# A change to a kernel

A Trainium2 kernel in raw Bass. Each change is traced through the code before it is run; then its result is given, and at the end why.

## The inputs

The reference program's inputs, by name, type and shape:

~~~text
x: float32 [8, 256, 512]
ctx_2048: float32 [8, 256, 512]
mask_BxS2_bk0: bool [8, 256]
L0_xattn_q_w: float32 [512, 512]
L0_xattn_q_b: float32 [512]
L0_xattn_k_w: float32 [512, 512]
L0_xattn_k_b: float32 [512]
L0_xattn_v_w: float32 [512, 512]
L0_xattn_v_b: float32 [512]
L0_xattn_k_img_w: float32 [512, 512]
L0_xattn_k_img_b: float32 [512]
L0_xattn_v_img_w: float32 [512, 512]
L0_xattn_v_img_b: float32 [512]
L0_xattn_o_w: float32 [512, 512]
L0_xattn_o_b: float32 [512]
L0_xattn_norm_q_w: float32 [512]
L0_xattn_norm_k_w: float32 [512]
L0_xattn_norm_k_img_w: float32 [512]
L0_ffn_gate_weight: float32 [64, 512]
L0_ffn_w_gate: float32 [64, 512, 192]
L0_ffn_w_up: float32 [64, 512, 192]
L0_ffn_w_down: float32 [64, 192, 512]
L1_ffn_gate_w: float32 [1408, 512]
L1_ffn_up_w: float32 [1408, 512]
L1_ffn_down_w: float32 [512, 1408]
L1_ffn_gate_s: float32 [1408]
L1_ffn_up_s: float32 [1408]
L1_ffn_down_s: float32 [512]
~~~

## The kernel

This version passes the check below. Parts that the changes do not touch are left out, as marked.

~~~python
from contextlib import ExitStack
import numpy as np
import concourse.bass as bass
from concourse import mybir
F32 = mybir.dt.float32
F32R = mybir.dt.float32r
F16 = mybir.dt.float16
I32 = mybir.dt.int32
U32 = mybir.dt.uint32
U8 = mybir.dt.uint8
ALU = mybir.AluOpType
ACT = mybir.ActivationFunctionType
AX = mybir.AxisListType
P = 128
B, S, D = 8, 256, 512
T = B * S
NT = T // P
TPB = S // P
# ... lines 19 to 21 left out
E, K, I = 64, 8, 192
NBLK = T * K // P + E
GB = 4
# ... lines 25 to 28 left out
F, FC = 1408, 1408 // P
# ... lines 30 to 32 left out
class Steps:
    def __init__(self, nc, ctx, name, names, lag=4):
        self.sem, self.names, self.lag, self.at = ctx.enter_context(nc.semaphore(name)), names, lag, 0
# ... lines 36 to 43 left out
    def wait(self, eng, unit, name):
        eng.wait_ge(self.sem, self.value(unit, name))
def apart(eng, sem):
    eng.sem_inc(sem, 1)
class Chain:
    def __init__(self, nc, ctx, name, eng=None):
        self.sem, self.n, self.eng = ctx.enter_context(nc.semaphore(name)), 0, eng
# ... lines 51 to 54 left out
def project(nc, x_in, xT_in, ctxT_in, wT_in, rows_in, X, qT, kT, V, ident, scratch, spare_row):
# ... lines 56 to 58 left out
    with ExitStack() as ctx:
        sb = lambda name, shape, dt=F32: ctx.enter_context(nc.sbuf_tensor(name, shape, dt))
        ps = lambda name, shape, dt=F32: ctx.enter_context(nc.psum_tensor(name, shape, dt))
        sem = lambda name: ctx.enter_context(nc.semaphore(name))
# ... lines 63 to 77 left out
        s_rows, s_o, s_id, s_mean_w, s_eps, s_apart = sem("p_rows"), sem("p_o"), sem("p_id"), sem("p_mean_w"), sem("p_eps"), sem("p_apart")
# ... lines 79 to 93 left out
        def _(eng):
# ... lines 95 to 117 left out
            eng.dma_start(three, rows_in[0:3, :].unsqueeze(0).to_broadcast([P, 3, D])).then_inc(s_rows, 16)
            context(1)
            eng.dma_start(two[:, :, :], rows_in[3:5, :].unsqueeze(0).to_broadcast([P, 2, D])).then_inc(s_rows, 16)
            tokens(0)
            residual(0)
            eng.dma_start(o_row, rows_in[5:6, :].to_broadcast([P, D])).then_inc(s_o, 16)
# ... lines 124 to 132 left out
        def _(eng):
# ... lines 134 to 142 left out
            eng.wait_ge(s_o, 16)
            for t in tiles:
# ... lines 145 to 148 left out
                eng.tensor_tensor(X[:, t, :], X[:, t, :], o_row, ALU.add)
        @block.tensor
        def _(eng):
            for x in (peK, peV, peQ, peKT, peQT):
                x.start(eng)
            def products(psum, high, low, w, first, ready):
                for c in range(DC):
                    if first:
# ... lines 157 to 279 left out
        def _(eng):
# ... lines 281 to 297 left out
            def k_bias(t):
                peK.wait(eng, t, "k")
                dveK.done(eng.tensor_tensor(pk[:, :], pk[:, :], k_row, ALU.add), "kb")
# ... lines 301 to 303 left out
            def v_bias(t):
                peV.wait(eng, t, "v")
                dveV.done(eng.tensor_tensor(V[:, t, :], pv[:, :], v_row, ALU.add), "vb")
            def q_scaled(t):
                peQ.wait(eng, t, "q")
                poolR.wait(eng, tile[t], "rstd")
                dveQ.done(eng.scalar_tensor_tensor(pq[t % 2][:, :], pq[t % 2][:, :], rstd[:, tile[t]:tile[t] + 1], q_row, ALU.mult, ALU.add), "qb")
# ... lines 311 to 316 left out
            def moments(t):
                eng.wait_ge(s_x[t // 4], 16)
                apart(eng, s_apart)
# ... lines 320 to 322 left out
                apart(eng, s_apart)
# ... lines 324 to 363 left out
    return [s_qw, s_mean, s_centred, s_high, s_low, s_mean_w, s_eps, s_id, s_o, s_rows] + [x.sem for x in (peK, peV, peQ, peKT, peQT, dveC, dveX, dveV, dveK, dveQ, dveS, actC, actX, actK, actQ, actKT, actQT, poolR)]
def attend(nc, a, used_up, qT, kT, V, Wraw, Wo, ident, y_dram, ffn_gu, ffn_d):
    GH, PAIR, UNITS = range(HG), 2, B * DC
# ... lines 367 to 370 left out
    with ExitStack() as ctx:
# ... lines 372 to 374 left out
        prob = sb("prob", [P, BUFS, PAIR, TPB, S])
        probT = sb("probT", [P, 2, HG, TPB, S])
        pS = [ps(f"pS{i}", [P, PAIR, TPB, S]) for i in range(2)]
        pT = [ps(f"pT{j}", [P, TPB, S]) for j in range(PAIR)]
        pO = [ps(f"pO{j}", [P, S]) for j in range(2)]
        peS, peO = Steps(nc, ctx, "a_peS", ["S"]), Steps(nc, ctx, "a_peO", ["O"])
# ... lines 381 to 391 left out
        def _(eng):
# ... lines 393 to 395 left out
            rest = y_dram.rearrange("(n p) d -> n p d", p=P)[T * K // P:NBLK]
            eng.wait_ge(s_zero, 1)
            for n in range(NBLK - T * K // P):
# ... lines 399 to 403 left out
            eng.wait_ge(s_rest, 16 * (NBLK - T * K // P))
# ... lines 405 to 411 left out
        def _(eng):
            for x in (peS, peT, peO):
                x.start(eng)
            def scores(s):
                u, x, b, g = place_of(s)
                actE.wait(eng, s - 2, "E")
                for h in range(TPB):
                    for i in range(PAIR):
                        rows = bass.ts(x * PAIR + i, HD)
                        m = eng.matmul(pS[s % 2][:, i, h, :], qT[rows, g, b * S + h * P:b * S + (h + 1) * P], kT[rows, g, bass.ts(b, S)],
                                       start=True, stop=True)
                peS.done(m, "S")
# ... lines 424 to 442 left out
            for s in slots:
                if s < SLOTS:
                    scores(s)
# ... lines 446 to 450 left out
        def _(eng):
            for x in (dveM, dveR, dveT):
                x.start(eng)
            for s in slots:
                if s < SLOTS:
                    peS.wait(eng, s, "S")
# ... lines 457 to 473 left out
        def _(eng):
            for x in (actE, actT, actO):
                x.start(eng)
            for s in slots:
# ... lines 478 to 495 left out
                if s % PAIRS == 0 and 0 <= s // PAIRS - 3 < UNITS:
                    u = s // PAIRS - 3
                    peO.wait(eng, u, "O")
                    actO.done(eng.activation(qT[:, u % DC, bass.ts(u // DC, S)], pO[u % 2][:, :], ACT.Copy), "O")
        @block.gpsimd
        def _(eng):
            poolN.start(eng)
            eng.memset(zero[:, :], 0.0).then_inc(s_zero, 1)
            for s in range(SLOTS):
                dveR.wait(eng, s, "R")
                for i in range(PAIR):
                    w = prob[:, s % BUFS, i, :, :]
                    poolN.done(eng.tensor_tensor(w, w, inv[:, s % BUFS, i, :].unsqueeze(2).to_broadcast([P, TPB, S]), ALU.mult), f"N{i}")
# ... lines 509 to 512 left out
def by_unit(eng, one, n, unroll, peel):
    assert (n - peel) % unroll == 0 and peel % unroll == 0
    with eng.Fori(0, (n - peel) // unroll) as i:
        for u in range(unroll):
            one(i * unroll + u, u, lambda k: True)
    for t in range(n - peel, n):
        one(t, t % unroll, lambda k, t=t: t + k < n)
def route(nc, a, h_dram, X, qT, Wo, L, mask16, cum16, m8, ident):
    tiles, HBUF = range(NT), 4
    THREE = ((0, 0), (0, 1), (1, 0))
    with ExitStack() as ctx:
        sb = lambda name, shape, dt=F32: ctx.enter_context(nc.sbuf_tensor(name, shape, dt))
        ps = lambda name, shape, dt=F32: ctx.enter_context(nc.psum_tensor(name, shape, dt))
        sem = lambda name: ctx.enter_context(nc.semaphore(name))
# ... lines 527 to 532 left out
        s_r, s_h, s_half, s_apart = sem("r_r"), [sem(f"r_h{i}") for i in range(HBUF)], sem("r_half"), sem("r_apart")
# ... lines 534 to 536 left out
        dveB = Steps(nc, ctx, "r_dveB", ["l", "top", "rest", "mask", "cum"])
# ... lines 538 to 618 left out
        def _(eng):
# ... lines 620 to 625 left out
            def residual(t):
                peO.wait(eng, t, "o")
                dveX.done(eng.tensor_tensor(X[:, t, :], po[t % 2][:, :], X[:, t, :], ALU.add), "x")
                dveX.wait(eng, t, "x")
                apart(eng, s_apart)
# ... lines 631 to 641 left out
            def best(t):
                dveB.wait(eng, t, "l")
                apart(eng, s_apart)
                dveB.done(eng.max(m8[:, t, :], L[:, t, :]), "top")
            def others(t):
                dveB.wait(eng, t, "top")
                apart(eng, s_apart)
                dveB.done(eng.match_replace(rest[:, :], m8[:, t, :], L[:, t, :], -3e38), "rest")
            def chosen(t):
                dveB.wait(eng, t, "rest")
                dveB.done(eng.tensor_tensor(mask16[:, t, :], L[:, t, :], rest[:, :], ALU.not_equal), "mask")
            def counted(t):
                dveB.wait(eng, t, "mask")
                if t == 0:
                    dveB.done(eng.tensor_copy(cum16[:, 0, :], mask16[:, 0, :]), "cum")
                else:
                    dveB.done(eng.tensor_tensor(cum16[:, t, :], cum16[:, t - 1, :], mask16[:, t, :], ALU.add), "cum")
# ... lines 659 to 674 left out
def place(nc, a, W, Wgu, ffn_gu, s_ffn, L, mask16, cum16, m8, slot8, w8, blk_tok, endb, blk_tab, tab_dram):
    ROUND = 1.5 * 2.0 ** 23
    with ExitStack() as ctx:
        sb = lambda name, shape, dt=F32: ctx.enter_context(nc.sbuf_tensor(name, shape, dt))
        ps = lambda name, shape, dt=F32: ctx.enter_context(nc.psum_tensor(name, shape, dt))
        sem = lambda name: ctx.enter_context(nc.semaphore(name))
        before, ones16 = sb("before", [P, P], F16), sb("ones16", [P, P], F16)
        nblk, one_e, end, first16 = sb("nblk", [P, E]), sb("one_e", [P, E]), sb("end", [P, E]), sb("first16", [P, E], F16)
        key, key8 = sb("key", [P, NT, E]), sb("key8", [P, NT, K])
        slot_f, blk_f, row_f, step = [sb(n, [P, NT, K]) for n in ("slot_f", "blk_f", "row_f", "step")]
        it_i, it_row, it_blk = sb("it_i", [P, NTAB + 1], I32), sb("it_row", [P, P], F16), sb("it_blk", [P, NTAB + 1], F16)
        tok_i, tok_half = sb("tok_i", [P, NT], I32), sb("tok_half", [P, NT])
        hotr, hotb = sb("hotr", [P, 2, K, P], F16), sb("hotb", [P, 2, K, NTAB + 1], F16)
        b_i, b_f, be, tab = sb("b_i", [P, 2], I32), sb("b_f", [P, 2, 2]), sb("be", [P, 2, 2]), sb("tab", [P, 2, 2], I32)
        new, le = sb("new", [P, 2]), sb("le", [P, 4, E])
        e8, total, winv = sb("e8", [P, NT, K]), sb("total", [P, NT]), sb("winv", [P, NT])
# ... lines 691 to 693 left out
        found = [sb(f"found{n}", [P, NT, K]) for n in range(2)]
# ... lines 695 to 700 left out
        s_tab, s_tab2, s_apart = sem("l_tab"), sem("l_tab2"), sem("l_apart")
# ... lines 702 to 704 left out
        def _(eng):
# ... lines 706 to 723 left out
            eng.tensor_tensor(marked[:, :, :], mask16[:, :, :], order[:, :].unsqueeze(1).to_broadcast([P, NT, E]), ALU.mult).then_inc(s_mark, 1)
        @block.tensor
        def _(eng):
# ... lines 727 to 734 left out
            for i in range(2):
                eng.matmul(prank[i][:, :], ones16[:, :], first16[:, :].unsqueeze(1).to_broadcast([P, 8, E]),
                           start=False, stop=True).then_inc(s_slot, 1)
            for t in range(NT):
                dveH.wait(eng, t, "hot")
                actH.wait(eng, t, "hot")
                for k in range(K):
                    m = eng.matmul(plist[:, :], hotr[:, t % 2, k, :], hotb[:, t % 2, k, :], start=t == 0 and k == 0, stop=t == NT - 1 and k == K - 1)
                peL.done(m, "list")
        @block.scalar
        def _(eng):
# ... lines 746 to 753 left out
            for t in range(NT):
                peL.wait(eng, t - 2, "list")
                for k in range(K - STEPS(t)):
# ... lines 757 to 772 left out
        def _(eng):
            dveH.start(eng)
            link = Chain(nc, ctx, "l_dvec", eng)
            eng.tensor_tensor(e8[:, :, :], m8[:, :, :], m8[:, :, 0:1].to_broadcast([P, NT, K]), ALU.subtract)
            eng.tensor_tensor(L[:, :, :], L[:, :, :], m8[:, :, 0:1].to_broadcast([P, NT, E]), ALU.subtract).then_inc(s_sub, 1)
# ... lines 778 to 780 left out
            link(eng.tensor_scalar(nblk[:, :], nblk[:, :], (P - 1) / 2, 1.0 / P, ALU.add, ALU.mult))
            link(eng.tensor_scalar(nblk[:, :], nblk[:, :], ROUND, -ROUND, ALU.add, ALU.add))
            link(eng.tensor_tensor_scan(end[:, :], one_e[:, :], nblk[:, :], 0.0, ALU.mult, ALU.add))
            eng.tensor_tensor(first16[:, :], end[:, :], nblk[:, :], ALU.subtract).then_inc(s_first, 1)
            eng.tensor_copy(endb[:, :], end[:, :])
            for i in range(2):
                eng.wait_ge(s_slot, i + 1)
                half = slice(i * 8, i * 8 + 8)
                link(eng.scalar_tensor_tensor(key[:, half, :], prank[i][:, :].rearrange("p (t e) -> p t e", e=E), SLOT_TOP, mask16[:, half, :], ALU.add, ALU.mult))
# ... lines 790 to 792 left out
            link(eng.tensor_scalar(slot_f[:, :, :], key8[:, :, :], -1.0, SLOT_TOP, ALU.mult, ALU.add))
            link(eng.tensor_scalar(blk_f[:, :, :], slot_f[:, :, :], -(P - 1) / 2, 1.0 / P, ALU.add, ALU.mult))
            link(eng.tensor_scalar(blk_f[:, :, :], blk_f[:, :, :], ROUND, -ROUND, ALU.add, ALU.add))
            eng.tensor_scalar(step[:, :, :], blk_f[:, :, :], -1.0, -0.5, ALU.mult, ALU.add).then_inc(s_step, 1)
            link(eng.scalar_tensor_tensor(row_f[:, :, :], blk_f[:, :, :], -float(P), slot_f[:, :, :], ALU.mult, ALU.add))
            eng.wait_ge(s_iota, 1)
            link(eng.tensor_tensor(le[:, :, :], end[:, :].unsqueeze(1).to_broadcast([P, 4, E]),
                                   b_f[:, :, :].rearrange("p i v -> p (i v)").unsqueeze(2).to_broadcast([P, 4, E]), ALU.is_le))
# ... lines 801 to 816 left out
            def with_experts():
                eng.wait_ge(s_mark, 1)
                link(eng.tensor_tensor(both[:, :, :], part[:, :, :], marked[:, :, :], ALU.add))
# ... lines 820 to 831 left out
            def weighted():
                link(eng.tensor_tensor(bits[0][:, :, :], bits[0][:, :, :], bits[1][:, :, :], ALU.bitwise_or))
                link(eng.tensor_tensor(w8[:, :, :], bits[0][:, :, :].bitcast(F32), winv[:, :].unsqueeze(2).to_broadcast([P, NT, K]), ALU.mult))
            for t in range(NT):
                peL.wait(eng, t - 2, "list")
                for k in range(K):
                    eng.tensor_scalar(hotr[:, t % 2, k, :], it_row[:, :], row_f[:, t, k:k + 1], tok_half[:, t:t + 1], ALU.is_equal, ALU.mult)
                for k in range(K - STEPS(t), K):
# ... lines 840 to 861 left out
class ExpertWeights:
    def __init__(self, nc, ctx, both, a):
        sb = lambda name, shape, dt=F32: ctx.enter_context(nc.sbuf_tensor(name, shape, dt))
        sem = lambda name: both.enter_context(nc.semaphore(name))
# ... lines 866 to 894 left out
    def raw_free(self, eng, n, s_apart):
        for low in (self.s_low_gu, self.s_low_d):
            eng.wait_ge(low, n + 1)
            apart(eng, s_apart)
    def ready_d(self, eng, n):
        eng.wait_ge(self.s_low_d, n + 1)
def used_groups(eng, endb):
    end = eng.value_load(endb[0:1, E - 1:E], min_val=T * K // P, max_val=NBLK)
    return eng.snap((end + GB - 1) // GB, min_val=T * K // P // GB, max_val=NBLK // GB)
def each_group(eng, begin, groups, one):
    least, four = T * K // P // GB, 4
    if begin < least:
        with eng.Fori(begin, least) as i:
            one(i)
    with eng.Fori(0, (NBLK // GB - least) // four) as n:
        first = eng.snap(n * four + least, min_val=least, max_val=NBLK // GB - four)
        with eng.If(first < groups):
            with eng.Fori(0, four) as j:
                i = eng.snap(first + j, min_val=least, max_val=NBLK // GB - 1)
                with eng.If(i < groups):
                    one(i)
# ... lines 916 to 918 left out
    eng.wait_ge(s_root, 1)
    link(eng.reciprocal(lnp[:, :, 0], lnp[:, :, 0]))
    link(eng.scalar_tensor_tensor(lnp[:, :, 1], mv[:, :, 0], -1.0, lnp[:, :, 0], ALU.mult, ALU.mult))
def experts(nc, block, ctx, h_dram, y_dram, W, Wgu, ffn_d, X, slot8, w8, spares, low_bits, s_ffn, s_over, blk_tok, endb, blk_tab, ident):
    with ExitStack() as held_here:
        sb = lambda name, shape, dt=F32: held_here.enter_context(nc.sbuf_tensor(name, shape, dt))
        ps = lambda name, shape, dt=F32: held_here.enter_context(nc.psum_tensor(name, shape, dt))
        sem = lambda name: ctx.enter_context(nc.semaphore(name))
        idx = [sb(f"idx{n}", [P, GB], U32) for n in range(2)]
        identr, s_identr = sb("identr", [P, P], F32R), sem("m_identr")
        hidTl = sb("hidTl", [P, 2, P], F32R)
        xg, xT = sb("xg", [P, GB, D], F32R), [sb(f"bxT{h}", [P, 2, DC, P], F32R) for h in "hl"]
        act_g, hid, hidTm, y = sb("act_g", [P, 2, I]), sb("hid", [P, 2, I]), sb("hidTm", [P, 2, 2, P], F32R), sb("y", [P, 2, D])
        px, pg, ph, py = [[ps(f"m_{n}{i}", [P, D]) for i in range(2)] for n in ("x", "g", "h", "y")]
        s_g, s_apart = [sem(f"m_g{u}") for u in range(GB)], sem("m_apart")
        s_y, s_clear = [sem(f"m_y{u}") for u in range(2)], sem("m_clear")
        held = spares[:, :, :].rearrange("p i (n d) -> p (i n) d", d=D)
        rounds = [range(WORDS * r, min(WORDS * (r + 1), FC)) for r in range(len(WORDS_AT))]
        s_words, dveD = [sem(f"m_words{r}") for r in range(len(rounds))], Steps(nc, ctx, "m_dveD", ["words"])
        peX, peG = Steps(nc, ctx, "m_peX", ["xT"]), Steps(nc, ctx, "m_peG", ["g"])
        peH, peY = Steps(nc, ctx, "m_peH", ["hT"]), Steps(nc, ctx, "m_peY", ["y"])
        dveX, dveH, dveT = Steps(nc, ctx, "m_dveX", ["xTl"]), Steps(nc, ctx, "m_dveH", ["h"]), Steps(nc, ctx, "m_dveT", ["hTc", "hTl"])
        actX, actS = Steps(nc, ctx, "m_actX", ["xTh"]), Steps(nc, ctx, "m_actS", ["silu"])
        actT, actY = Steps(nc, ctx, "m_actT", ["hTh"]), Steps(nc, ctx, "m_actY", ["y"])
# ... lines 943 to 949 stand in the diff
        def entry(eng, b):
            e = eng.value_load(blk_tab[0:1, bass.ds((b + 2) * 2, 1)], min_val=0, max_val=E - 1)
            return e, eng.snap(e % NWB, min_val=0, max_val=NWB - 1)
        def begun(eng, b, most=E - NWB):
            return eng.value_load(blk_tab[0:1, bass.ds((b + 2) * 2 + 1, 1)], min_val=0, max_val=most)
        def split_next(eng, e, first, part):
            with eng.If(e > 0):
                n = e + (NWB - 1)
                peY.wait(eng, first - 1, "y")
                part(eng, n, n % NWB)
        @block.sync
        def _(eng):
            def one(b, u):
                e = begun(eng, b)
                actY.wait(eng, b, "y")
                eng.dma_start(y_dram[bass.ts(b, P), :], y[:, u % 2, :]).then_inc(s_y[u % 2], 16)
                with eng.If(e > 0):
                    with eng.If(e < E - NWB):
                        W.landed(eng, W.s_landing[NWB], e + 1)
                        with eng.If(e < E - NWB - 1):
                            W.raw_free(eng, e + 1, s_apart)
                            W.load(eng, begun(eng, b, E - NWB - 2) + (NWB + 1), (e + 1) % NWB, W.s_landing[NWB])
            def stores(i):
                for u in range(GB):
                    one(i * GB + u, u)
# ... lines 975 to 978 left out
            W.raw_free(eng, 0, s_apart)
            W.load(eng, NWB, 0, W.s_landing[NWB])
            W.landed(eng, W.s_landing[NWB], 1)
            W.raw_free(eng, 1, s_apart)
# ... lines 983 to 999 left out
        def _(eng):
# ... lines 1001 to 1003 left out
            def gather(i, u, half):
# ... lines 1005 to 1007 left out
                apart(eng, s_apart)
# ... lines 1009 to 1016 left out
            ends = [eng.value_load(endb[0:1, E - K + k:E - K + k + 1], min_val=E - K + k + 1, max_val=NBLK) for k in early]
# ... lines 1018 to 1022 left out
            least, four = T * K // P // GB, 4
# ... lines 1024 to 1026 left out
            with eng.Fori(0, (NBLK // GB - least) // four) as n:
                first = eng.snap(n * four + least, min_val=least, max_val=NBLK // GB - four)
                with eng.If(first < groups):
                    with eng.Fori(0, four // 2) as j:
                        for half in range(2):
                            i = eng.snap(first + j * 2 + half, min_val=least, max_val=NBLK // GB - 1)
# ... lines 1033 to 1036 left out
            for k in early:
                eng.wait_ge(s_y[0], (ends[k] + 1) // 2 * 16 + 16)
                eng.wait_ge(s_y[1], ends[k] // 2 * 16 + 16)
                apart(eng, s_apart)
                for i in firsts:
                    n = k * TPB + i
                    if n >= AHEAD:
                        eng.wait_ge(s_early[n % AHEAD], n // AHEAD * 16)
# ... lines 1045 to 1047 left out
                    apart(eng, s_apart)
                    eng.indirect_dma_start(raw_rows[n % len(raw_rows)], None, y_dram, bass.IndirectOffsetOnAxis(ap=slot8[:, i, k:k + 1], axis=0)).then_inc(s_early[n % AHEAD], 16)
# ... lines 1050 to 1052 left out
        def _(eng):
# ... lines 1054 to 1095 left out
            def one(i, u, before, following):
                b = i * GB + u
                needed = needs(b + 1, following[0])
                turn(b + 2, (u + 2) % GB, i + 1 + (u + 2) // GB)
                gate_up(b + 1, (u + 1) % GB, *following, needed)
                after = entry(eng, b + 2)
                turn_hidden(b, u)
                if before is not None:
                    down(b - 1, (u - 1) % GB, *before)
                return after
            kept = [(eng.alloc_register(f"m_e{n}"), eng.alloc_register(f"m_buf{n}")) for n in range(3)]
            def group(i, before, this, following):
                for u in range(GB):
                    after = one(i, u, before, following)
# ... lines 1110 to 1118 left out
            down(eng.snap(used * GB - 1, min_val=T * K // P - 1, max_val=NBLK - 1), GB - 1, *taken()[0])
        @block.vector
        def _(eng):
# ... lines 1122 to 1156 left out
            def one(b, u, before, first):
                turned(b + 2, u + 2)
                if first and u == 0:
                    W.low_gu(eng, 2, 2)
                e = begun(eng, b - 1)
                split_next(eng, before, b - 2, W.low_d)
                split_next(eng, e, b - 1, W.low_gu)
                hidden(b + 1, u + 1)
                lows(b, u)
                if first and u == 0:
                    W.low_d(eng, 2, 2)
                return e
            def blocks(i, first):
                before = begun(eng, i * GB - 2)
                for u in range(GB):
                    before = one(i * GB + u, u, before, first)
# ... lines 1173 to 1199 left out
            for k in early:
                for i in firsts:
                    n = k * TPB + i
                    eng.wait_ge(s_early[n % AHEAD], (n // AHEAD + 1) * 16)
                    if k > 0:
                        dveE.wait(eng, 0, f"k{k - 1}_{i}")
                    dveE.done(eng.scalar_tensor_tensor(X[:, i, :], raw_rows[n % len(raw_rows)], w8[:, i, k:k + 1], X[:, i, :], ALU.mult, ALU.add), f"k{k}_{i}")
        @block.scalar
        def _(eng):
# ... lines 1209 to 1228 left out
            def one(i, u, before, first):
                b = i * GB + u
                turned(b + 2, u + 2)
                if first and u == 0:
                    W.high_gu(eng, 2, 2)
                    W.high_d(eng, 2, 2)
                e = begun(eng, b - 1)
                split_next(eng, before, b - 2, W.high_d)
                split_next(eng, e, b - 1, W.high_gu)
                silu(b + 1, u + 1)
                highs(b, u)
                if not (first and u == 0):
                    out(b - 1, (u - 1) % GB, None if first and u < 3 else i * 32 + (u + 1) // 2 * 16)
                return e
# ... lines 1243 to 1248 left out
            def group(i, first):
                before = begun(eng, i * GB - 2)
                for u in range(GB):
                    before = one(i, u, before, first)
            group(0, True)
            each_group(eng, 1, used, lambda i: group(i, False))
            last = eng.snap(used * GB - 1, min_val=T * K // P - 1, max_val=NBLK - 1)
            out(last, GB - 1, eng.snap(used * 32, min_val=T * K // P * 8, max_val=NBLK * 8))
        return dveE
def finish(nc, block, ctx, a, out, y_dram, X, spares, spare, slot8, w8, Wgu, ffn_d, low_bits, s_ffn, s_over, added, ident):
    TI, fs, GUB = range(TPB), range(FC), 3
    downs = [(i, f) for i in TI for f in fs]
    TURN_AT = FC + 5
    ADDS = {0: 2, 1: 3, 2: 2, 3: 1, 4: 1, 8: 1}
    GATHERS = {1: 1, 2: 2, 3: 1, 4: 1, 5: 1, 6: 1, 7: 1}
    GATHERS_2, GATHERS_3 = {0: 2, 1: 2, 2: 2, 3: 1}, {4: 1, 5: 1, 6: 1, 7: 1, 8: 1, 9: 1, 10: 2}
    with ExitStack() as held_here:
        sb = lambda name, shape, dt=F32: held_here.enter_context(nc.sbuf_tensor(name, shape, dt))
        ps = lambda name, shape, dt=F32: held_here.enter_context(nc.psum_tensor(name, shape, dt))
        sem = lambda name: ctx.enter_context(nc.semaphore(name))
        Wdn = sb("ffn_d", [P, FC, D], F32R)
        hT = [sb(f"hT_{h}", [P, FC, S], F32R) for h in ("high", "low")]
        G = sb("G", [P, TPB, K, D])
        memT, mem = sb("memT_sb", [P, DC, S]), sb("mem_sb", [P, TPB, D])
        open8, neg, valid = sb("mask_b", [P, B, S], U8), sb("neg", [P, S]), sb("valid", [P, B])
        stats, mv, lnp = sb("n_stats", [P, TPB, 6]), sb("n_mv", [P, TPB, 2]), sb("n_lnp", [P, TPB, 2])
        stats4, mv4, lnp4 = sb("n_stats4", [P, TPB, 6]), sb("n_mv4", [P, TPB, 2]), sb("n_lnp4", [P, TPB, 2])
        xn = spare[0].rearrange("p (i d) -> p i d", i=TPB)
        x3T = spare[1].rearrange("p (i c n) -> p i c n", i=TPB, c=DC)
        x4T = [sb(f"x4T_{h}", [P, DC, S], F32R) for h in ("high", "low")]
        score, nmax, tot, inv = sb("score", [P, TPB, S]), sb("nmax", [P, TPB, 2]), sb("mtot", [P, TPB]), sb("minv", [P, TPB])
        pr, prT = sb("mp", [P, TPB, S]), sb("mpT", [P, TPB, TPB, P])
        gs, us, ds_ = sb("gate_s", [P, FC]), sb("up_s", [P, FC]), sb("down_s", [P, D])
        gl, hid, o = sb("gl", [P, 2, S]), sb("f_hid", [P, 2, S]), sb("f_o", [P, TPB, D])
        ones, minus_half = sb("f_ones", [P, 1]), sb("minus_half", [P, TPB])
        odd_f, odd, exact = sb("odd_f", [P, D]), sb("odd", [P, 1]), sb("exact", [1, 1], I32)
        px, py = [[ps(f"f_{n}{i}", [P, D]) for i in range(2)] for n in ("x", "y")]
# ... lines 1286 to 1292 stand in the diff
        poolR, poolR4 = Steps(nc, ctx, "f_poolR", ["eps", "rstd"]), Steps(nc, ctx, "f_poolR4", ["eps4", "rstd4"])
        peC = Steps(nc, ctx, "f_peC", each("x3T", "s", "pT", "r", "x4T"))
        peG, peY = Steps(nc, ctx, "f_peG", [f"g{f}" for f in fs]), Steps(nc, ctx, "f_peY", each("y"))
        dveA = Steps(nc, ctx, "f_dveA", [f"k{k}_{i}" for k in range(K) for i in TI] + each("st", "mv") + ["shift"])
        dveC = Steps(nc, ctx, "f_dveC", ["neg"] + each("sc", "max", "nmax", "inv", "invv", "x", "st4", "mv4") + ["shift4"] + each("x4Tl"))
        dveH = Steps(nc, ctx, "f_dveH", [f"h{f}" for f in fs])
        dveY = Steps(nc, ctx, "f_dveY", [n for i in TI for n in (f"s{i}", f"o{i}")])
# ... lines 1300 to 1306 stand in the diff
            one(B - 1, False, False)
        @block.sync
# ... lines 1309 to 1319 stand in the diff
            added.wait(eng, 0, f"k{K - 1}_{TPB - 1}")
# ... lines 1321 to 1330 stand in the diff
                    eng.dma_start(out[bass.ts(b * TPB + i, P), :], o[:, i, :]).then_inc(s_o[i], 16)
            by_batch(eng, one)
            for s in s_o:
                eng.wait_ge(s, 16 * (B + 1))
        @block.gpsimd
        def _(eng):
            for x in (poolH, poolR, poolR4):
                x.start(eng)
            places = [(i, k) for k in range(K) for i in TI]
            def gather(b, which):
                for i, k in which:
                    if b > 1:
                        dveA.wait(eng, b - 1, f"k{k}_{i}")
                        apart(eng, s_apart)
                    t = b * TPB + i
                    eng.indirect_dma_start(G[:, i, k, :], None, y_dram,
                                           bass.IndirectOffsetOnAxis(ap=slot8[:, t, k:k + 1], axis=0)).then_inc(s_g[i][k], 16)
            def low(b, f):
                actH.wait(eng, b, f"h{f}")
                poolH.done(eng.tensor_tensor(hT[1][:, f, :], hid[:, f % 2, :], hT[0][:, f, :].bitcast(F32), ALU.subtract), f"l{f}")
            def deviations(b, step, written, tag, m, ln):
                written.wait(eng, b, f"mv{tag}{TPB - 1}")
                apart(eng, s_apart)
                step.done(eng.tensor_scalar_add(ln[:, :, 0], m[:, :, 1], LN_EPS), "eps" + tag)
                step.wait(eng, b, "eps" + tag)
                step.done(eng.tensor_tensor(ln[:, :, 0], ln[:, :, 0], minus_half[:, :], ALU.pow), "rstd" + tag)
            def deviations_a(b):
                deviations(b, poolR, dveA, "", mv, lnp)
            def deviations_4(b):
                deviations(b, poolR4, dveC, "4", mv4, lnp4)
            eng.wait_ge(s_over, 1)
            Chain(nc, ctx, "f_poolc", eng)(eng.memset(minus_half[:, :], -0.5))
            gather(1, places[:3])
            deviations_a(0)
            gather(1, places[3:])
            gather(2, places[:4])
            deviations_4(0)
            gather(2, places[4:9])
            deviations_a(1)
            for b in range(B):
                n, of_2, beside = 0, 9, GATHERS if b > 0 else GATHERS_3
                for f in fs:
                    low(b, f)
# ... lines 1374 to 1380 stand in the diff
                        n += beside.get(f, 0)
                if b < B - 3:
                    gather(b + 3, places[n:n + 4])
                if b < B - 2:
                    deviations_a(b + 2)
                if b < B - 3:
                    gather(b + 3, places[n + 4:])
        @block.tensor
        def _(eng):
            for x in (peC, peG, peY):
                x.start(eng)
            def turn(b, step, ready):
                for i in TI:
                    actC.wait(eng, b, f"{ready}{i}")
                    if step == "x3T":
                        dveC.wait(eng, b - 1, f"x4Tl{i}")
                    else:
                        dveC.wait(eng, b, f"x{i}")
                    for c in range(DC):
# ... lines 1400 to 1406 stand in the diff
                    for c in range(DC):
                        m = eng.matmul(psc[:, i, :], x3T[:, i, c, :], memT[:, c, :], start=c == 0, stop=c == DC - 1)
                    peC.done(m, f"s{i}")
            def turn_probs(b):
                for i in TI:
                    actC.wait(eng, b, f"e{i}")
                    for kt in range(TPB):
                        m = eng.transpose(ppT[:, i, bass.ts(kt, P)], pr[:, i, bass.ts(kt, P)], ident[:, :])
# ... lines 1415 to 1420 stand in the diff
                    peC.done(m, f"r{i}")
            eng.wait_ge(s_over, 1)
            turn(0, "x3T", "n")
            scores(0)
            eng.wait_ge(s_odd, 1)
            eng.matmul(py[0][0:1, 0:1], odd[:, :], ones[:, :], start=True, stop=True).then_inc(s_sum, 1)
            turn_probs(0)
            read(0)
            eng.wait_ge(s_exact, 1)
            apart(eng, s_apart)
            all_exact = eng.value_load(exact[0:1, 0:1], min_val=0, max_val=1)
            turn(0, "x4T", "n4_")
            def gate_up(b, more, way, late):
                beside = {1: lambda: turn(b + 1, "x3T", "n"), 2: lambda: scores(b + 1), 4: lambda: turn_probs(b + 1), 6: lambda: read(b + 1)}
                for f in fs:
                    if more and f - late in beside:
                        beside[f - late]()
                    if f < GUB:
                        dveH.wait(eng, b - 1, f"h{[x for x in fs if x % GUB == f][-1]}")
                    else:
                        dveH.wait(eng, b, f"h{f - GUB}")
                    for n in range(2):
                        for c in range(DC):
                            for part, x in enumerate(x4T):
                                m = eng.matmul(pgu[f % GUB][:, bass.ts(n, S)], Wgu[:, n, c, bass.ts(f, P)].bitcast(way), x[:, c, :].bitcast(way),
                                               start=c == 0 and part == 0, stop=c == DC - 1 and part == 1)
                    peG.done(m, f"g{f}")
            def down(b, more, way):
                eng.wait_ge(s_ffn, 32)
                for at, (i, f) in enumerate(downs):
                    if more and at == TURN_AT:
                        turn(b + 1, "x4T", "n4_")
                    if f == 0:
                        dveY.wait(eng, b - 1, f"s{i}")
                    if i == 0:
                        poolH.wait(eng, b, f"l{f}")
                    for part, h in enumerate(hT):
                        m = eng.matmul(py[i][:, :], h[:, f, bass.ts(i, P)].bitcast(way), Wdn[:, f, :].bitcast(way),
                                       start=f == 0 and part == 0, stop=f == FC - 1 and part == 1)
                    if f == FC - 1:
                        peY.done(m, f"y{i}")
            def one(b, more, way, late=0):
                dveC.wait(eng, b, f"x4Tl{TPB - 1}")
                apart(eng, s_apart)
# ... lines 1465 to 1471 stand in the diff
            at = [x.at for x in (peC, peG, peY)]
            with eng.If(all_exact > 0):
                batches(F32R)
            for x, n in zip((peC, peG, peY), at):
                x.at = n
            with eng.If(all_exact < 1):
                batches(F32)
        @block.vector
        def _(eng):
            for x in (dveA, dveC, dveH, dveY):
                x.start(eng)
            link = Chain(nc, ctx, "f_link", eng)
            eng.wait_ge(s_over, 1)
            link(eng.memset(ones[:, :], 1.0))
            def add_expert(b, i, k):
                t = b * TPB + i
                if k > 0:
                    dveA.wait(eng, b, f"k{k - 1}_{i}")
                eng.wait_ge(s_g[i][k], b * 16)
                dveA.done(eng.scalar_tensor_tensor(X[:, t, :], G[:, i, k, :], w8[:, t, k:k + 1], X[:, t, :], ALU.mult, ALU.add), f"k{k}_{i}")
            def moments(b, step, tag, last, written, st, m):
                for i in TI:
                    if last:
                        written.wait(eng, b, last.format(i))
                    apart(eng, s_apart)
                    step.done(eng.bn_stats(st[:, i, :], X[:, b * TPB + i, :]), f"st{tag}{i}")
                for i in TI:
                    step.wait(eng, b, f"st{tag}{i}")
                    apart(eng, s_apart)
# ... lines 1501 to 1504 left out
            def moments_a(b):
                moments(b, dveA, "", f"k{K - 1}_{{}}", dveA, stats, mv)
            def scales_a(b):
                scales(b, dveA, poolR, "", mv, lnp)
            def negatives(b):
                dveC.wait(eng, b - 1, f"sc{TPB - 1}")
                dveC.done(eng.tensor_scalar(neg[:, :], open8[:, b, :], 1.0, 1e30, ALU.subtract, ALU.mult), "neg")
            def maxima(b):
                dveC.wait(eng, b, "neg")
                peC.wait(eng, b, f"s{TPB - 1}")
                for i in TI:
                    actC.wait(eng, b - 1, f"e{i}")
                    dveC.done(eng.scalar_tensor_tensor(score[:, i, :], psc[:, i, :], D ** -0.5, neg[:, :], ALU.mult, ALU.add), f"sc{i}")
                for i in TI:
                    dveC.wait(eng, b, f"sc{i}")
                    dveC.done(eng.tensor_reduce(nmax[:, i, 0:1], score[:, i, :], axis=AX.X, op=ALU.max), f"max{i}")
                for i in TI:
                    dveC.wait(eng, b, f"max{i}")
                    dveC.done(eng.tensor_scalar_mul(nmax[:, i, 1:2], nmax[:, i, 0:1], -1.0), f"nmax{i}")
            def inverses(b):
                for i in TI:
                    actC.wait(eng, b, f"e{i}")
                    dveC.done(eng.reciprocal(inv[:, i:i + 1], tot[:, i:i + 1]), f"inv{i}")
                for i in TI:
                    dveC.wait(eng, b, f"inv{i}")
                    dveC.done(eng.tensor_tensor(inv[:, i:i + 1], inv[:, i:i + 1], valid[:, bass.ds(b, 1)], ALU.mult), f"invv{i}")
            def add_read(b):
                for i in TI:
# ... lines 1533 to 1535 left out
                    dveC.done(eng.scalar_tensor_tensor(X[:, t, :], px[i][:, :], inv[:, i:i + 1], X[:, t, :], ALU.mult, ALU.add), f"x{i}")
# ... lines 1537 to 1543 left out
            def low(b):
                for i in TI:
# ... lines 1546 to 1549 left out
            def store(b, i):
                peY.wait(eng, b, f"y{i}")
                eng.wait_ge(s_o[i], (b + 1) * 16)
                dveY.done(eng.tensor_tensor(o[:, i, :], py[i][:, :], ds_[:, :], ALU.mult), f"s{i}")
                dveY.wait(eng, b, f"s{i}")
                dveY.done(eng.tensor_tensor(o[:, i, :], o[:, i, :], X[:, b * TPB + i, :], ALU.add), f"o{i}")
            def find_odd():
                link(eng.tensor_scalar(low_bits[:, :], low_bits[:, :], LOW_BITS, None, ALU.bitwise_and))
                link(eng.tensor_copy(odd_f[:, :], low_bits[:, :]))
                link(eng.tensor_reduce(odd[:, :], odd_f[:, :], axis=AX.X, op=ALU.max))
                eng.sem_inc(s_odd, 1)
            def find_exact():
                eng.wait_ge(s_sum, 1)
                link(eng.tensor_scalar(exact[:, :], py[0][0:1, 0:1], 0.0, None, ALU.is_equal))
                eng.sem_inc(s_exact, 1)
            adds = [(i, k) for k in range(K) for i in TI]
            def add(b, which):
                for i, k in which:
                    add_expert(b, i, k)
            for i in TI:
                added.wait(eng, 0, f"k{K - 1}_{i}")
            eng.sem_inc(dveA.sem, TPB * K)
            dveA.at = TPB * K
            moments_a(0)
            scales_a(0)
            eng.wait_ge(s_m, 16)
# ... lines 1576 to 1591 stand in the diff
            def one(b, more, more2, late=0):
                beside = {0: negatives, 1: maxima, 5: read_in, 6: moments_4, 8: scales_4}
                n = 0
                for f in fs:
                    actG.wait(eng, b, f"g{f}")
                    if f < 2:
                        poolH.wait(eng, b - 1, f"l{FC - 2 + (f + 1) % 2}")
                    else:
                        poolH.wait(eng, b, f"l{f - 2}")
                    dveH.done(eng.scalar_tensor_tensor(hid[:, f % 2, :], pgu[f % GUB][:, S:2 * S], us[:, f:f + 1], gl[:, f % 2, :],
                                                       ALU.mult, ALU.mult), f"h{f}")
                    if more and f - late in beside:
                        beside[f - late](b + 1)
                    if more2:
                        add(b + 2, adds[n:n + ADDS.get(f, 0)])
                        n += ADDS.get(f, 0)
                if more2:
                    add(b + 2, adds[n:])
                    moments_a(b + 2)
                store(b, 0)
                if more:
                    low(b + 1)
                if more2:
                    scales_a(b + 2)
                store(b, 1)
            by_batch(eng, one)
        @block.scalar
        def _(eng):
# ... lines 1620 to 1622 left out
            def norm(b, written, tag, ln, step):
                written.wait(eng, b, "shift" + tag)
                for i in TI:
# ... lines 1626 to 1629 left out
                    apart(eng, s_apart)
# ... lines 1631 to 1633 left out
            def turned_3(b):
                for i in TI:
# ... lines 1636 to 1638 left out
            def exps(b):
                for i in TI:
# ... lines 1641 to 1644 left out
            def turned_probs(b):
                peC.wait(eng, b, f"pT{TPB - 1}")
                for i in TI:
# ... lines 1648 to 1651 left out
            def high_4(b):
                for i in TI:
# ... lines 1654 to 1661 left out
            def one(b, more, more2, late=0):
                beside = {0: turned_3, 1: exps, 3: turned_probs}
                for f in fs:
                    peG.wait(eng, b, f"g{f}")
                    if f < 2:
                        dveH.wait(eng, b - 1, f"h{FC - 2 + f}")
                    else:
                        dveH.wait(eng, b, f"h{f - 2}")
                    actG.done(eng.activation(gl[:, f % 2, :], pgu[f % GUB][:, 0:S], ACT.Silu, scale=gs[:, f:f + 1]), f"g{f}")
                    if f > 0:
                        high(b, f - 1)
                    if late and f == 0:
                        norm_3(1)
                    if more and f - late in beside:
                        beside[f - late](b + 1)
                high(b, FC - 1)
                if more:
                    norm_4(b + 1)
                    high_4(b + 1)
                if more2:
                    norm_3(b + 2)
            by_batch(eng, one)
def build(nc, a, out):
    h_dram = nc.dram_tensor("h_rows", (T, D), F32).ap()
    y_dram = nc.dram_tensor("y_rows", (NBLK * P, D), F32).ap()
    tab_dram = nc.dram_tensor("block_table", (NTAB, 2), I32).ap()
    ffn_gu, ffn_d = nc.dram_tensor("ffn_gu_words", (P, 2 * DC * F), F32).ap(), nc.dram_tensor("ffn_d_words", (P, FC * D), F32).ap()
    with ExitStack() as ctx:
        sb = lambda name, shape, dt=F32, ctx=ctx: ctx.enter_context(nc.sbuf_tensor(name, shape, dt))
        X, ident = sb("X", [P, NT, D]), sb("ident", [P, P])
        slot8, w8 = sb("slot8", [P, NT, K], U32), sb("w8", [P, NT, K])
# ... lines 1693 to 1698 left out
        m8 = low_bits[:, 0:NT * K].bitcast(F32).rearrange("p (t k) -> p t k", t=NT)
        with ExitStack() as first:
            qT, kT, V = sb("qT", [P, DC, T], ctx=first), sb("kT", [P, DC, T], ctx=first), sb("V", [P, NT, D], ctx=first)
            used_up = project(nc, a["x"], a["xT"], a["ctxT"], a["attn_wT"], a["rows"], X, qT, kT, V, ident, spares, low_bits[:, :].bitcast(F32))
            Wraw, Wo = sb("wo_raw", [P, DC, D], ctx=first), [sb(f"wo_{h}", [P, DC, D], F32R, ctx=first) for h in ("high", "low")]
# ... lines 1704 to 1706 left out
        s_ffn = ctx.enter_context(nc.semaphore("s_ffn"))
        both = ctx.enter_context(ExitStack())
        s_over = ctx.enter_context(nc.semaphore("s_over"))
        with ExitStack() as moe:
            W = ExpertWeights(nc, moe, both, a)
            place(nc, a, W, Wgu, ffn_gu, s_ffn, L, mask16, cum16, m8, slot8, w8, blk_tok, endb, blk_tab, tab_dram)
            block = both.enter_context(nc.Block())
            added = experts(nc, block, both, h_dram, y_dram, W, Wgu, ffn_d, X, slot8, w8, spares, low_bits, s_ffn, s_over, blk_tok, endb, blk_tab, ident)
        finish(nc, block, both, a, out, y_dram, X, spares, spare, slot8, w8, Wgu, ffn_d, low_bits, s_ffn, s_over, added, ident)
def lay_out(i):
# ... lines 1717 to 1719 left out
    mem = f["ctx_2048"].reshape(B, S, DC, P)
    down = f["L0_ffn_w_down"]
    gu = np.concatenate([f["L0_ffn_w_gate"], f["L0_ffn_w_up"]], axis=2)
    return {
# ... lines 1724 to 1731 left out
        "memT": np.ascontiguousarray(mem.transpose(3, 0, 2, 1)),
        "mem": chunks(f["ctx_2048"].reshape(T, D)),
        "mask": f["mask_BxS2_bk0"],
# ... lines 1735 to 1741 left out
def kernel(**inputs):
# ... lines 1743 to 1750 left out
    return got.results[0]["out"].reshape(B, S, D)
~~~

## The check

Each version is built for the chip and then run in the instruction-level simulator with its race detector on. The run must end, and the outputs must be finite and agree with the reference within bounds. A version can fail by a data race, a semaphore race, a deadlock, NaN or inf, wrong values, a read of memory that it has not written, or a refusal by the build. The simulator fills memory that was never written with NaN and refuses most reads of bytes that still belong to an earlier tile. The race detector takes semaphore waits and drains, with what follows from them, as order. Queue order serves between TensorE's matmuls and transposes, except in the row-tile case below; on another engine it does not order a compute instruction's write after an earlier compute instruction's read, whatever the distance. It also counts as data races, when nothing orders them, two engines on one PSUM bank and 32-partition quadrant, reads included; two matmuls from different row tiles of one tiling mode into one bank and quadrant; and two Pool instructions in which different Q7 cores both read or both write the same 16 partitions, the cores being counted from each operand's start partition. A wait on an engine's compute instruction covers its earlier compute instructions. Most reads of SBUF or PSUM bytes last written under another tensor's name are refused, padding included.

## Change 1, to the kernel above

~~~diff
--- before.py
+++ after.py
@@ -943,7 +943,7 @@
         poolI = Steps(nc, ctx, "m_poolI", ["idx"])
         firsts, early = range(TPB), range(K)
         raw_rows = [W.raw_gu[:, :, :].rearrange("p c f -> p (c f)")[:, bass.ts(n, D)] for n in range(NWB * DC * 2 * I // D)] + [W.raw_d[:, n, :] for n in range(NWB * 2)]
-        AHEAD = 3
+        AHEAD = 4
         s_early, dveE = [sem(f"m_early{n}") for n in range(AHEAD)], Steps(nc, ctx, "m_dveE", [f"k{k}_{i}" for k in early for i in firsts])
         dveB = Steps(nc, ctx, "m_dveB", ["bits"])
         THREE = ((0, 0), (0, 1), (1, 0))
@@ -1286,7 +1286,7 @@
         pgu, psc = [ps(f"f_g{i}", [P, D]) for i in range(GUB)], ps("f_sc", [P, TPB, S])
         ppT = px[0][:, :].rearrange("p (i n) -> p i n", i=TPB)
         s_g, s_m, s_s, s_apart = [[sem(f"f_g{i}_{k}") for k in range(K)] for i in TI], sem("f_m"), sem("f_s"), sem("f_apart")
-        s_mem, s_o = sem("f_mem"), [sem(f"f_o{i}") for i in TI]
+        s_memT, s_mem, s_o = sem("f_memT"), sem("f_mem"), [sem(f"f_o{i}") for i in TI]
         s_odd, s_sum, s_exact = sem("f_odd"), sem("f_sum"), sem("f_exact")
         each = lambda *names: [f"{n}{i}" for n in names for i in TI]
         poolH = Steps(nc, ctx, "f_poolH", [f"l{f}" for f in fs])
@@ -1300,7 +1300,7 @@
         actC = Steps(nc, ctx, "f_actC", each("n", "x3T", "e", "pT") + each("n4_", "x4Th"))
         actG, actH = Steps(nc, ctx, "f_actG", [f"g{f}" for f in fs]), Steps(nc, ctx, "f_actH", [f"h{f}" for f in fs])
         def by_batch(eng, one):
-            one(0, True, True, 1)
+            one(0, True, True, 2)
             with eng.Fori(1, B - 2) as b:
                 one(b, True, True)
             one(B - 2, True, False)
@@ -1309,11 +1309,15 @@
         def _(eng):
             for s in s_o:
                 eng.sem_inc(s, 16)
+            def load_T(b):
+                eng.dma_start(memT[:, :, :], a["memT"][:, b, :, :]).then_inc(s_memT, 16)
             def load(b):
-                eng.dma_start(memT[:, :, :], a["memT"][:, b, :, :]).then_inc(s_mem, 16)
                 eng.dma_start(mem[:, :, :], a["mem"][:, bass.ts(b, TPB), :]).then_inc(s_mem, 16)
+            load_T(0)
+            eng.dma_start(open8[:, :, :], a["mask"].unsqueeze(0).to_broadcast([P, B, S])).then_inc(s_m, 16)
+            added.wait(eng, 0, f"k{K - 2}_{TPB - 1}")
+            apart(eng, s_apart)
             load(0)
-            eng.dma_start(open8[:, :, :], a["mask"].unsqueeze(0).to_broadcast([P, B, S])).then_inc(s_m, 16)
             eng.dma_start(gs[:, :], a["gate_s"]).then_inc(s_s, 16)
             eng.dma_start(us[:, :], a["up_s"]).then_inc(s_s, 16)
             eng.dma_start(ds_[:, :], a["down_s"].unsqueeze(0).to_broadcast([P, D])).then_inc(s_s, 16)
@@ -1321,10 +1325,12 @@
             apart(eng, s_apart)
             eng.dma_start(Wdn[:, :, :].rearrange("p f d -> p (f d)").bitcast(F32), ffn_d).then_inc(s_ffn, 16)
             peC.wait(eng, 0, f"r{TPB - 1}")
+            load_T(1)
             load(1)
             def one(b, more, more2, late=0):
                 if more2:
                     peC.wait(eng, b + 1, f"r{TPB - 1}")
+                    load_T(b + 2)
                     load(b + 2)
                 for i in TI:
                     dveY.wait(eng, b, f"o{i}")
@@ -1374,7 +1380,7 @@
                     if b == 0:
                         gather(2, places[of_2:of_2 + GATHERS_2.get(f, 0)])
                         of_2 += GATHERS_2.get(f, 0)
-                    if b < B - 1 and f == 7 + (b == 0):
+                    if b < B - 1 and f == 7 + 2 * (b == 0):
                         deviations_4(b + 1)
                     if b < B - 3:
                         gather(b + 3, places[n:n + beside.get(f, 0)])
@@ -1400,7 +1406,7 @@
                         m = eng.transpose(px[i][:, bass.ts(c, P)], xn[:, i, bass.ts(c, P)], ident[:, :])
                     peC.done(m, f"{step}{i}")
             def scores(b):
-                eng.wait_ge(s_mem, (b + 1) * 32)
+                eng.wait_ge(s_memT, (b + 1) * 16)
                 for i in TI:
                     actC.wait(eng, b, f"x3T{i}")
                     dveC.wait(eng, b - 1, f"sc{TPB - 1}")
@@ -1415,6 +1421,7 @@
                     peC.done(m, f"pT{i}")
             def read(b):
                 actC.wait(eng, b, f"pT{TPB - 1}")
+                eng.wait_ge(s_mem, (b + 1) * 16)
                 for i in TI:
                     for kt in range(TPB):
                         m = eng.matmul(px[i][:, :], prT[:, i, kt, :], mem[:, kt, :], start=kt == 0, stop=kt == TPB - 1)
@@ -1465,7 +1472,7 @@
                 gate_up(b, more, way, late)
                 down(b, more, way)
             def batches(way):
-                one(0, True, way, 1)
+                one(0, True, way, 2)
                 with eng.Fori(1, B - 1) as b:
                     one(b, True, way)
                 one(B - 1, False, way)
@@ -1576,16 +1583,16 @@
             link(eng.tensor_reduce(valid[:, :], open8[:, :, :], axis=AX.X, op=ALU.max))
             negatives(0)
             find_odd()
-            add(1, adds[:5])
+            add(1, adds[:2])
             maxima(0)
             find_exact()
-            add(1, adds[5:12])
+            add(1, adds[2:9])
             read_in(0)
             moments_4(0)
             scales_4(0)
-            add(1, adds[12:14])
+            add(1, adds[9:12])
             low(0)
-            add(1, adds[14:])
+            add(1, adds[12:])
             moments_a(1)
             scales_a(1)
             eng.wait_ge(s_s, 48)
~~~

### Trace

1. Hunks in order.
   - `AHEAD` 3 to 4: `s_early` becomes four semaphores, indexed `n % AHEAD`, thresholds `n // AHEAD`.
   - New semaphore `s_memT` (`f_memT`) beside `s_mem`.
   - `by_batch`: `late` 1 to 2 for batch 0 on the engines that use it.
   - Sync: `load` split into `load_T` (memT, `s_memT`) and `load` (mem, `s_mem`); the mask DMA comes earlier; `load(0)` waits on `added` `k6_1`, then `apart`. Later batches issue both.
   - Pool: for b = 0, `deviations_4(1)` moves from f = 8 to f = 9.
   - PE: `scores` waits `s_memT >= (b+1)*16`; `read` gains `s_mem >= (b+1)*16`; `one(0, True, way, 2)`.
   - Vector prologue: `add(1, ...)` cut at 2, 9, 12 instead of 5, 12, 14.

2. Does the early stream still count correctly? n = k*2+i runs 0..15. Pool waits `s_early[n % AHEAD] >= n // AHEAD * 16` for n >= 4: n = 4 waits sem 0 for 16, n = 9 waits sem 1 for 32, n = 15 waits sem 3 for 48. Vector waits `(n // AHEAD + 1) * 16`: n = 0 sem 0 for 16, n = 9 sem 1 for 48, n = 15 sem 3 for 64. Each semaphore gets four DMAs of 16, and a new one is issued only after the last has reached its full count. The Trainium skill's DMA page warns that two DMAs in flight on one semaphore can fill each other's count; here there is never more than one per semaphore.

3. Does one more gather in flight overwrite a row still in use? Rows are `raw_rows[n % len(raw_rows)]`. The length is 3*NWB + 2*NWB = 5*NWB, and `W.low_gu(eng, 2, 2)` suggests at least three buffers, so 15 rows or more. Four consecutive gathers hit four different rows. A reuse could occur only at n = 15. An `s_early` wait never showed that Vector had read a row, only that data had landed, so protection of a reuse cannot come from AHEAD. Lines 1045 to 1047 are left out and do not appear in the diff.

4. Is `memT` counted right? `load_T(0)` gives 16, and `scores(0)` waits 16. `load_T(1)` follows `peC.wait(eng, 0, "r1")`; r1 comes after `scores(0)` on PE, so the first load was already waited for. In the loop `load_T(b+2)` follows r1 of b+1, which follows `scores(b+1)` with its wait of (b+2)*16. One DMA is in flight per semaphore. The last, b+2 = 7, brings 128, and `scores(7)` waits 128. Matmul reads of memT in batch b+1 are complete at r1, since PE matmuls complete in program order.

5. Is `mem` written before each read? `read(0)` waits `s_mem >= 16`, the count of `load(0)`. `read(1)` waits 32, `read(7)` waits 128. The only printed reader of `mem` is the matmul in `read`, directly under the new wait. Overwrite: `load(1)` is behind r1 of batch 0, and `load(b+2)` behind r1 of b+1. Closed by those waits.

6. Could the new sync wait be circular? `added` is `dveE`; `k6_1` is done by Vector at n = 13, inside `experts`. That needs early gathers 0..13, which need `s_y` counts from stores earlier on the sync queue. Nothing printed on that path needs the finish part of sync. The same queue already waits for `k7_1` a few lines later, so this adds only an earlier point on the same counter. `K - 2` = 6 and `TPB - 1` = 1 form a name in the list. Delayed DMAs (mem, gs, us, ds_) have consumers behind `s_mem` and `s_s`. The mask goes no later than before; `s_m >= 16` still matches one DMA.

7. Memory reuse: `mem` lies in space freed by the experts phase. Its first load now starts later with an extra order, so no earlier access loses protection. memT and open8 are issued at the same queue point after the same waits.

8. Vector prologue against Pool. Slices [:2], [2:9], [9:12], [12:] cover 0..15 in the `dveA` name order. Pool: `gather(1, places[:3])`, `deviations_a(0)`, rest of gather 1, `gather(2, places[:4])` needing adds 0..3 of batch 1, `deviations_4(0)`, `gather(2, places[4:9])` needing adds 4..8, `deviations_a(1)`. Vector blocks in `scales_4(0)` on `rstd4`. By then nine adds are done, so Pool passes `gather(2, places[:4])` and reaches `deviations_4(0)`, whose `mv4` was made by `moments_4(0)`. Four adds were required; nine are available. Then 12, 16, `moments_a(1)` release the remainder. No cycle.

9. Batch 0 with late = 2. PE: turn x3T at f = 3, scores 4, turn_probs 6, read 8. Scalar: turned_3 at 2, exps 3, turned_probs 5. Vector: negatives 2, maxima 3, read_in 7, moments_4 8, scales_4 10. FC = 11, so f = 10 is the last and nothing is dropped.
   - PE turn before g3 needs `n` of batch 1: `norm_3(1)` at Scalar f = 0. Scalar at f = 2 waits for it after g2, already issued.
   - Scores before g4 need turned_3 at f = 2. Vector maxima after h3 waits for scores; PE needs only h0 for g3 and h1 for g4.
   - turn_probs before g6 needs exps at Scalar f = 3, which needs maxima. Scalar turned_probs at f = 5 follows g5, then waits for the transposes ahead of g6.
   - read before g8 needs turned_probs and `s_mem >= 32`; Vector read_in after h7 waits for it. g7 precedes it on PE. Closed.

10. Pool f = 9 in batch 0: `low(0, 9)` needs actH h9, given by Scalar at f = 10 after g10; g10 needs dveH h8 and PE g10 (dveH h7). Vector reaches h9 with l7, after `moments_4(1)` at f = 8. Then Vector h10 needs l8, already done, and `scales_4(1)` waits for `rstd4`, made by Pool after `low(0, 9)`. Nothing there needs Vector beyond h9. `low(0, 10)` follows. GATHERS_3 reaches place 7 by f = 10, while Vector has nine adds of batch 2 done at f = 4. The tail `gather(3, places[8:12])` waits for adds Vector makes after `scales_4(1)`, released by f = 9. Closed.

11. Among the buffers touched at shifted times, neg, psc, px, prT, mv4 and lnp4 in batch 0 move one step later with their waits kept. Steady batches have late = 0.

12. Legality: the new waits are plain wait expressions of the form already used with a loop register; the DMAs are the old ones split. Two extra semaphores are added; the total cannot be formed, but the limit is the 256 on the core, of which some are reserved, and the printed sets are far below it.

13. Weighing: no fault was found. The riskiest new access is the matmul read of `mem` in `read`, no longer covered by the wait in `scores`; `eng.wait_ge(s_mem, (b + 1) * 16)` closes it. The remaining risk is in left-out lines around the early gathers. Forecast: it passes.

Verdict before the run: it passes the check (chance of passing: 88 in 100).

### Result

The version passed the check. It also gave the right result on a Trainium2 chip.

## Why change 1 passed

A near version failed with a semaphore race:

~~~text
SemaphoreRace: PE (I-16836) waits for semaphore $255 f_mem >= 16, which can be met by SP (I-15937) (incremented it to 16) and also by SP (I-15941) (incremented it to 32): on hardware the wait may pass after either.
~~~

From that version to this one:

~~~diff
--- before.py
+++ after.py
@@ -1287,5 +1287,5 @@
         ppT = px[0][:, :].rearrange("p (i n) -> p i n", i=TPB)
         s_g, s_m, s_s, s_apart = [[sem(f"f_g{i}_{k}") for k in range(K)] for i in TI], sem("f_m"), sem("f_s"), sem("f_apart")
-        s_mem, s_o = sem("f_mem"), [sem(f"f_o{i}") for i in TI]
+        s_memT, s_mem, s_o = sem("f_memT"), sem("f_mem"), [sem(f"f_o{i}") for i in TI]
         s_odd, s_sum, s_exact = sem("f_odd"), sem("f_sum"), sem("f_exact")
         each = lambda *names: [f"{n}{i}" for n in names for i in TI]
@@ -1311,5 +1311,5 @@
                 eng.sem_inc(s, 16)
             def load_T(b):
-                eng.dma_start(memT[:, :, :], a["memT"][:, b, :, :]).then_inc(s_mem, 16)
+                eng.dma_start(memT[:, :, :], a["memT"][:, b, :, :]).then_inc(s_memT, 16)
             def load(b):
                 eng.dma_start(mem[:, :, :], a["mem"][:, bass.ts(b, TPB), :]).then_inc(s_mem, 16)
@@ -1406,6 +1406,6 @@
                         m = eng.transpose(px[i][:, bass.ts(c, P)], xn[:, i, bass.ts(c, P)], ident[:, :])
                     peC.done(m, f"{step}{i}")
-            def scores(b, first=None):
-                eng.wait_ge(s_mem, first or (b + 1) * 32)
+            def scores(b):
+                eng.wait_ge(s_memT, (b + 1) * 16)
                 for i in TI:
                     actC.wait(eng, b, f"x3T{i}")
@@ -1422,5 +1422,5 @@
             def read(b):
                 actC.wait(eng, b, f"pT{TPB - 1}")
-                eng.wait_ge(s_mem, (b + 1) * 32)
+                eng.wait_ge(s_mem, (b + 1) * 16)
                 for i in TI:
                     for kt in range(TPB):
@@ -1429,5 +1429,5 @@
             eng.wait_ge(s_over, 1)
             turn(0, "x3T", "n")
-            scores(0, 16)
+            scores(0)
             eng.wait_ge(s_odd, 1)
             eng.matmul(py[0][0:1, 0:1], odd[:, :], ones[:, :], start=True, stop=True).then_inc(s_sum, 1)
~~~

The riskiest place is the split of one counted pair of DMAs into two that PE needs at different times. In the near version `load_T` and `load` both raised `s_mem`. `scores(0, 16)` waited for 16, while `load_T(0)` and `load(0)` could be in flight together. The message names exactly this: PE waits for `f_mem >= 16`, met by SP (I-15937) to 16 and also by SP (I-15941) to 32. I-15937 is likely the memT load and I-15941 the mem load.

The rule comes from the message, and the Trainium skill's DMA page gives the same hazard: engines finish independently, so a second DMA on a shared semaphore can fill the first one's count.

Here `load_T` raises `s_memT` and `load` raises `s_mem`. `scores` waits `(b + 1) * 16` on the first and `read` the same on the second: 16 for batch 0, 128 for batch 7. No second DMA on either semaphore is issued before the last was waited for, because `peC.wait(eng, 0, f"r{TPB - 1}")`, or the same wait for `b + 1`, stands before each new pair, and `r1` follows both PE waits. The kernel before the change also put two DMAs on `s_mem`, but waited `(b + 1) * 32`, which only both together reach.

The trace in hindsight. The forecast was right. Steps 4 and 5 decided it, with one DMA in flight per semaphore and a wait before each reader.

Step 10 is false in "`gather(3, places[8:12])` waits for adds Vector makes after `scales_4(1)`": `ADDS` gives nine adds by f = 4 and a tenth at f = 8, so adds 8 and 9 precede `scales_4(1)` at f = 10 and only 10 and 11 follow it. The absence of a cycle stands.

Step 3 guessed `NWB` from a call and rested on left-out lines. Step 7 assumed the memory layout. Step 12's "far below" rested on a total it could not form. The pass settles for the check the row reuse, the semaphore supply and the late = 2 order.

To carry over. When a pair of DMAs that shared one semaphore is split so that a reader waits for only the first, check that no other DMA in flight can help meet that wait's count; a separate semaphore per load, with the earlier load waited for before the next is issued, keeps it exact.
